# A change to a kernel

A Trainium2 kernel in Tile. Each change is traced through the code before it is run; then its result is given, and at the end why.

## The inputs

From the reference program:

~~~python
kernel_name = 'mk_adaln_d2_jaxref_r8_7e34f6'
~~~

The reference program's inputs, by name, type and shape:

~~~text
L0_attn_x: float32 [8, 256, 128]
L0_attn_W_qkv: float32 [128, 384]
L0_attn_b_qkv: float32 [384]
L0_attn_W_out: float32 [128, 128]
L0_attn_b_out: float32 [128]
L0_ffn_Wfc_s: float32 [128, 512]
L0_ffn_bfc_s: float32 [512]
L0_ffn_Wproj_s: float32 [512, 128]
L0_ffn_bproj_s: float32 [128]
L0_ffn_Wr: float32 [128, 8]
L0_ffn_Wfc: float32 [8, 128, 512]
L0_ffn_bfc: float32 [8, 512]
L0_ffn_Wproj: float32 [8, 512, 128]
L0_ffn_bproj: float32 [8, 128]
L0_c: float32 [8, 128]
L0_wmod: float32 [128, 768]
L1_attn_w_q: float32 [16, 64, 128]
L1_attn_w_k: float32 [16, 64, 128]
L1_attn_w_v: float32 [16, 64, 128]
L1_attn_w_o: float32 [128, 1024]
L1_ffn_gate_w: float32 [128, 16]
L1_ffn_gate_b: float32 [16]
L1_ffn_shared_wg: float32 [128, 64]
L1_ffn_shared_wu: float32 [128, 64]
L1_ffn_shared_wd: float32 [64, 128]
L1_ffn_experts_wg: float32 [16, 128, 64]
L1_ffn_experts_wu: float32 [16, 128, 64]
L1_ffn_experts_wd: float32 [16, 64, 128]
L1_c: float32 [8, 128]
L1_wmod: float32 [128, 768]
~~~

## The kernel

This version passes the check below. Parts that the changes do not touch are left out, as marked.

~~~python
import math
from contextlib import ExitStack
import concourse.bass as bass
import concourse.tile as tile
from concourse import mybir
from concourse.masks import make_causal_mask, make_identity
from concourse._compat import with_exitstack
F32 = mybir.dt.float32
BF16 = mybir.dt.bfloat16
AF = mybir.ActivationFunctionType
ALU = mybir.AluOpType
AX = mybir.AxisListType
P = 128
B, S = 8, 256
NT = B * S
TW = 512
NW = NT // TW
NTT = NT // P
H = 16
NG = H // 4
D0, D1 = 8, 64
E0, FC = 8, 4
E1, I1 = 16, 64
EPS = 1e-5
MASKED = -1e30
R_MIN, R_MAX = 1e-30, 1e20
@with_exitstack
def general_path(ctx: ExitStack, tc: tile.TileContext, i: dict, out: bass.AP):
    nc = tc.nc
    const = ctx.enter_context(tc.tile_pool(name="const", bufs=1))
    w1p = ctx.enter_context(tc.tile_pool(name="w1", bufs=1))
    xp = ctx.enter_context(tc.tile_pool(name="x", bufs=1))
    lnp = ctx.enter_context(tc.tile_pool(name="ln", bufs=2))
    small = ctx.enter_context(tc.tile_pool(name="small", bufs=4))
    ps = ctx.enter_context(tc.tile_pool(name="ps", bufs=1, space=bass.MemoryType.PSUM))
    def ps_a(shape, name):
        return ps.tile(shape, F32, tag="a", bufs=3, name=name)
    def ps_b(shape, name):
        return ps.tile(shape, F32, tag="b", bufs=2, name=name)
    def ps_c(shape, name):
        return ps.tile(shape, F32, tag="c", bufs=1, name=name)
    def ps_d(shape, name):
        return ps.tile(shape, F32, tag="d", bufs=2, name=name)
    turn = [0]
    def evacuate(dst, src):
        turn[0] += 1
        if turn[0] % 2:
            nc.vector.tensor_copy(dst, src)
        else:
            nc.scalar.copy(dst, src)
    def load(pool, name, eng):
        t = pool.tile(list(i[name].shape), F32, tag=name, name=name)
        eng.dma_start(out=t, in_=i[name])
        return t
    cT = [load(const, f"c{n}", nc.sync) for n in range(2)]
    x = []
    for w in range(NW):
        xw = xp.tile([P, TW], F32, tag=f"x{w}", name=f"x{w}")
        nc.sync.dma_start(out=xw, in_=i["x"][:, bass.ts(w, TW)])
        x.append(xw)
    h = [xp.tile([P, TW], F32, tag=f"h{w}", name=f"h{w}") for w in range(NW)]
    kb = [xp.tile([P, H * S], F32, tag=f"kb{n}", name=f"kb{n}") for n in range(2)]
    l0 = ExitStack()
    w0p = l0.enter_context(tc.tile_pool(name="w0", bufs=1))
# ... lines 65 to 69 left out
    ident = const.tile([P, P], F32, name="ident")
    make_identity(nc, ident)
    identb = const.tile([P, P], BF16, name="identb")
    nc.vector.tensor_copy(identb, ident)
    maskb = const.tile([P, P], BF16, name="maskb")
    make_causal_mask(nc, maskb, MASKED)
    eps = const.tile([P, 1], F32, name="eps")
    nc.vector.memset(eps, EPS)
    hm = const.tile([P, H], F32, name="hm")
    nc.gpsimd.memset(hm, 1.0)
    for base, cm, step in ((0, 1, -D0), (D0 - 1, -1, D0)):
        nc.gpsimd.affine_select(
            out=hm, in_=hm, compare_op=ALU.is_ge, fill=0.0, base=base,
            pattern=[[step, H]], channel_multiplier=cm,
        )
    rank = const.tile([P, E1], F32, name="rank")
# ... lines 86 to 88 left out
    wfc = w0p.tile([P, 1 + E0, FC * P], F32, name="wfc")
    wproj = w0p.tile([P, 1 + E0, FC, P], F32, name="wproj")
# ... lines 91 to 98 left out
    gate_b = w1p.tile([P, E1], F32, name="gate_b")
    nc.sync.dma_start(out=gate_b, in_=i["gate_b"].partition_broadcast(P))
    def modulation(n):
        sc = small.tile([P, B], F32, tag="sc", name=f"sc{n}")
        nc.scalar.activation(sc, cT[n], AF.Silu)
        mp = ps_c([P, 6, B], f"mp{n}")
        for k in range(6):
            nc.tensor.matmul(out=mp[:, k, :], lhsT=wmod[n][:, bass.ts(k, P)], rhs=sc, start=True, stop=True)
        md = const.tile([P, 6, B], F32, tag=f"md{n}", name=f"md{n}")
        nc.vector.tensor_copy(md, mp)
        for k in (1, 4):
            nc.vector.tensor_scalar_add(md[:, k, :], md[:, k, :], 1.0)
        for k in (2, 5):
            neg = small.tile([P, B], F32, tag="neg", name=f"neg{n}{k}")
            sign = small.tile([P, B], F32, tag="sign", name=f"sign{n}{k}")
            g = md[:, k, :]
            nc.vector.tensor_scalar(neg, g, -1.0, None, ALU.mult)
            nc.vector.tensor_scalar(sign, g, 0.0, 2.0, ALU.is_ge, ALU.mult)
            nc.vector.tensor_tensor(neg, neg, g, ALU.max)
            nc.vector.tensor_scalar(neg, neg, 0.25, None, ALU.max)
            nc.vector.scalar_tensor_tensor(g, sign, -1.0, neg, ALU.add, ALU.mult)
        return md
    md = [modulation(n) for n in range(2)]
    def layernorm(w, m, ks, kc, tag):
        nt = TW // P
        xt = ps_b([P, nt, P], f"xt{tag}")
        for j in range(nt):
            nc.tensor.transpose(xt[:, j, :], x[w][:, bass.ts(j, P)], ident)
        st = small.tile([P, nt, 6], F32, tag="st", name=f"st{tag}")
        mv = small.tile([P, nt, 2], F32, tag="mv", name=f"mv{tag}")
        for j in range(nt):
            nc.vector.bn_stats(st[:, j, :], xt[:, j, :])
            nc.vector.bn_aggr(mv[:, j, :], st[:, j, :])
        rstd = small.tile([P, nt, 1], F32, tag="rstd", name=f"rstd{tag}")
        nc.scalar.activation(rstd, mv[:, :, 1:2], AF.Sqrt, bias=eps)
        nc.vector.reciprocal(rstd, rstd)
        xn = lnp.tile([P, nt, P], F32, tag="xn", name=f"xn{tag}")
        for j in range(nt):
            nc.vector.tensor_scalar(xn[:, j, :], xt[:, j, :], mv[:, j, 0:1], rstd[:, j, :], ALU.subtract, ALU.mult)
        nt_ps = ps_b([P, TW], f"nt{tag}")
        for j in range(nt):
            nc.tensor.transpose(nt_ps[:, bass.ts(j, P)], xn[:, j, :], ident)
        for j in range(TW // S):
            b = w * (TW // S) + j
            c = bass.ts(j, S)
            nc.vector.tensor_scalar(
                h[w][:, c], nt_ps[:, c], m[:, kc, b : b + 1], m[:, ks, b : b + 1], ALU.mult, ALU.add
            )
    def batch_cols(tiles, b):
        return tiles[b * S // TW][:, bass.ds(b * S % TW, S)]
    def attention(pool, dh, project, scores, finish, layer):
        state = {}
        def stage_scores(b, g, part):
            if part == 0:
                state["sums", b, g] = small.tile([P, 8], F32, tag="sums", name=f"sums{layer}_{b}_{g}")
# ... lines 154 to 159 left out
            nm = small.tile([P, nh], F32, tag="nm", name=f"nm{tag}")
            nc.vector.tensor_reduce(nm, sc, AX.X, ALU.max, negate=True)
            pe = pool.tile([P, nh, nk], F32, tag="pe", bufs=3, name=f"pe{tag}")
# ... lines 163 to 169 left out
        def stage_transpose(b, g, part):
            tag = f"{layer}_{b}_{g}_{part}"
            pe = state.pop(("pe", b, g, part)).rearrange("p a k -> p (a k)")
            tp = ps_b([P, 4, P], f"tp{tag}")
            for j in range(4):
                nc.tensor.transpose(tp[:, j, :], pe[:, bass.ts(j, P)], ident)
            pt = pool.tile([P, 4, P], F32, tag="pt", bufs=3, name=f"pt{tag}")
            evacuate(pt, tp)
            state["pt", b, g, part] = pt
        def stage_values(b, g, part):
            pt = state.pop(("pt", b, g, part))
            v = state["v", b]
            if part == 0:
                state["o", b, g] = ps_c([P, 2, 4, dh], f"o{layer}_{b}_{g}")
                if g == 0:
                    state["osb", b] = pool.tile([P, 2, H, dh], F32, tag="osb", bufs=2, name=f"osb{layer}_{b}")
# ... lines 186 to 200 left out
            if part == 2:
                rs = small.tile([P, 2, 4, 1], F32, tag="rs", name=f"rs{layer}_{b}_{g}")
                sums = state.pop(("sums", b, g))
                nc.vector.reciprocal(rs.rearrange("p a k o -> p (a k o)"), sums)
                nc.vector.tensor_tensor(
                    state["osb", b][:, :, 4 * g : 4 * g + 4, :], state.pop(("o", b, g)),
                    rs.to_broadcast([P, 2, 4, dh]), ALU.mult,
                )
                if g == NG - 1:
                    finish(b, state.pop(("osb", b)))
        units = [(b, g, part) for b in range(B) for g in range(NG) for part in range(3)]
        state["v", 0] = project(0)
        for n in range(len(units) + 2):
            if n < len(units):
                b, g, part = units[n]
                stage_scores(b, g, part)
                if (g, part) == (1, 0) and b + 1 < B:
                    state["v", b + 1] = project(b + 1)
            if 1 <= n <= len(units):
                stage_transpose(*units[n - 1])
            if n >= 2:
                stage_values(*units[n - 2])
    def add_mask(sc, cols):
        n = sc.shape[1]
        nc.tensor.matmul(
            out=sc[:, :, cols], lhsT=identb, rhs=maskb.unsqueeze(1).to_broadcast([P, n, P]),
            start=False, stop=True,
        )
    def top2_weights(pool, p, ne, tag):
        shape = [P, NTT, ne]
        rk = rank[:, E1 - ne :].unsqueeze(1).to_broadcast(shape)
        work = pool.tile(shape, F32, tag="tw", name=f"tw{tag}")
        eq = pool.tile(shape, F32, tag="teq", name=f"teq{tag}")
        sel = pool.tile(shape, F32, tag="tsel", name=f"tsel{tag}")
        best = [pool.tile([P, NTT, 1], F32, tag=f"tb{k}", name=f"tb{k}{tag}") for k in range(2)]
        top = pool.tile([P, NTT, 1], F32, tag="ttop", name=f"ttop{tag}")
# ... lines 237 to 252 left out
    def router_logits(wr, ne, tag):
        lg = ps_c([P, NTT, ne], f"lg{tag}")
        for j in range(NTT):
            w, c = divmod(j * P, TW)
            nc.tensor.matmul(out=lg[:, j, :], lhsT=h[w][:, bass.ds(c, P)], rhs=wr, start=True, stop=True)
        return lg
    def gate_rows(pool, gates, tag):
        nt, ne = gates.shape[1], gates.shape[2]
        gm = pool.tile([P, nt, ne, P // ne], F32, tag="gm", bufs=2, name=f"gm{tag}")
        nc.gpsimd.tensor_copy(gm, gates.unsqueeze(3).to_broadcast([P, nt, ne, P // ne]))
        gp = ps_b([P, nt, P], f"gp{tag}")
        for j in range(nt):
            nc.tensor.transpose(gp[:, j, :], gm[:, j].rearrange("p a m -> p (a m)"), ident)
        return gp.rearrange("p a m -> p (a m)")
    for w in range(NW):
        layernorm(w, md[0], 0, 1, f"0a{w}")
    with tc.tile_pool(name="at0", bufs=2) as ap0:
        qT, kbd = {}, {}
        def project0(b):
            hb = batch_cols(h, b)
            qk = ps_d([P, 2, S], f"qk0_{b}")
            for k in range(2):
                nc.tensor.matmul(out=qk[:, k, :], lhsT=wqkv[:, bass.ts(k, P)], rhs=hb, start=True, stop=True)
            q = ap0.tile([P, S], F32, tag="q", name=f"q0_{b}")
            nc.vector.tensor_scalar(q, qk[:, 0, :], bqkv[:, 0:1], 1.0 / math.sqrt(D0), ALU.add, ALU.mult)
            k = ap0.tile([P, S], F32, tag="k", name=f"k0_{b}")
            nc.vector.tensor_scalar(k, qk[:, 1, :], bqkv[:, 1:2], None, ALU.add)
            kd = kb[b % 2].rearrange("p (n t) -> p n t", n=H)
            for n in range(H):
                nc.gpsimd.tensor_scalar(kd[:, n, :], k, hm[:, n : n + 1], 1.0, ALU.mult, ALU.mult)
            vp = ps_d([P, 2, P], f"vp0_{b}")
            for j in range(2):
                nc.tensor.matmul(
                    out=vp[:, j, :], lhsT=hb[:, bass.ts(j, P)], rhs=wqkv[:, bass.ts(2, P)], start=True, stop=True
                )
            v = ap0.tile([P, 2, P], F32, tag="v", name=f"v0_{b}")
            nc.vector.tensor_copy(v, vp)
            qT[b], kbd[b] = q, kd
            return v
        def scores0(sc, b, head, part):
            nh, nk = sc.shape[1], sc.shape[2]
            nc.tensor.matmul(
                out=sc, lhsT=qT[b][:, bass.ts(min(part, 1), P)], rhs=kbd[b][:, head : head + nh, 0:nk],
                start=True, stop=False,
            )
            add_mask(sc, bass.ds(nk - P, P))
        def finish0(b, osb):
            tp = ps_b([P, 2, P], f"ot0_{b}")
            for j in range(2):
                nc.tensor.transpose(tp[:, j, :], osb[:, j].rearrange("p n d -> p (n d)"), ident)
            aT = ap0.tile([P, S], F32, tag="aT", name=f"aT0_{b}")
            nc.vector.tensor_scalar(aT, tp.rearrange("p j t -> p (j t)"), bqkv[:, 2:3], None, ALU.add)
            y = ps_d([P, S], f"y0_{b}")
            nc.tensor.matmul(out=y, lhsT=wout, rhs=aT, start=True, stop=True)
            t = ap0.tile([P, S], F32, tag="t", name=f"t0_{b}")
            nc.vector.tensor_scalar(t, y, bout, md[0][:, 2, b : b + 1], ALU.add, ALU.mult)
            xb = batch_cols(x, b)
            nc.vector.tensor_tensor(xb, xb, t, ALU.add)
# ... lines 311 to 313 left out
    for w in range(NW):
        layernorm(w, md[0], 3, 4, f"0b{w}")
    with tc.tile_pool(name="ff0", bufs=2) as fp0, tc.tile_pool(name="rt0", bufs=1) as rp0:
        lg = router_logits(l0_wr, E0, "0")
        shape = [P, NTT, E0]
        pr = rp0.tile(shape, F32, name="pr0")
        red = rp0.tile([P, NTT, 1], F32, name="red0")
# ... lines 321 to 328 left out
        def ffn0_hidden(w, e):
            gb = None
            if e:
                gp = gate_rows(fp0, gates0[:, bass.ts(w, TW // P), e - 1 : e], f"0_{w}_{e}")
                gb = fp0.tile([P, TW], F32, tag="gb", name=f"gb0_{w}_{e}")
                nc.vector.tensor_copy(gb, gp)
            hs = fp0.tile([P, FC, TW], F32, tag="hs", name=f"hs0_{w}_{e}")
            for c in range(FC):
                hp = ps_a([P, TW], f"hp0_{w}_{e}_{c}")
                nc.tensor.matmul(out=hp, lhsT=wfc[:, e, bass.ts(c, P)], rhs=h[w], start=True, stop=True)
                nc.scalar.activation(hs[:, c, :], hp, AF.Gelu_apprx_tanh, bias=bfc[:, e, c : c + 1])
            return hs, gb
        def ffn0_project(w, e, hs, gb):
# ... lines 342 to 344 left out
            if e == 0:
                accs[w] = fp0.tile([P, TW], F32, tag="acc", name=f"acc0_{w}")
                nc.vector.tensor_scalar(accs[w], y, bproj[:, 0:1], None, ALU.add)
            else:
                t = fp0.tile([P, TW], F32, tag="t", name=f"tf0_{w}_{e}")
                nc.vector.scalar_tensor_tensor(t, y, bproj[:, e : e + 1], gb, ALU.add, ALU.mult)
                nc.vector.tensor_tensor(accs[w], accs[w], t, ALU.add)
            if e == E0:
                for j in range(TW // S):
# ... lines 354 to 357 left out
                    )
        jobs = [(w, e) for w in range(NW) for e in range(1 + E0)]
        ready = None
        for n in range(len(jobs) + 1):
            done, ready = ready, ffn0_hidden(*jobs[n]) if n < len(jobs) else None
            if n:
                ffn0_project(*jobs[n - 1], *done)
    l0.close()
    for w in range(NW):
        layernorm(w, md[1], 0, 1, f"1a{w}")
    NC1 = H // 2
    with tc.tile_pool(name="at1", bufs=2) as ap1:
        qT1 = {}
        kd1 = [k.rearrange("p (c n t) -> p c n t", c=NC1, n=2) for k in kb]
        def project1(b):
            hb = batch_cols(h, b)
            q = ap1.tile([P, NC1, S], F32, tag="q", name=f"q1_{b}")
            kd = kd1[b % 2]
            v = ap1.tile([P, 2, H * D1], F32, tag="v", name=f"v1_{b}")
            for c in range(0, NC1, 2):
                qp = ps_d([P, 2, S], f"qp1_{b}_{c}")
                for k in range(2):
                    nc.tensor.matmul(
                        out=qp[:, k, :], lhsT=w1["wq1"][:, bass.ts(c + k, P)], rhs=hb, start=True, stop=True
                    )
                nc.scalar.mul(q[:, c : c + 2, :], qp, 1.0 / math.sqrt(D1))
                kp = ps_d([P, 2, S], f"kp1_{b}_{c}")
                for k in range(2):
                    nc.tensor.matmul(
                        out=kp[:, k, :], lhsT=w1["wk1"][:, bass.ts(c + k, P)], rhs=hb, start=True, stop=True
                    )
                for k in range(2):
                    r = slice(k * D1, (k + 1) * D1)
                    evacuate(kd[r, c : c + 2, k, :], kp[r])
            for j in range(2):
                for k in range(2):
                    vp = ps_d([P, 512], f"vp1_{b}_{j}_{k}")
                    nc.tensor.matmul(
                        out=vp, lhsT=hb[:, bass.ts(j, P)], rhs=w1["wv1"][:, bass.ts(k, 512)], start=True, stop=True
                    )
                    evacuate(v[:, j, bass.ts(k, 512)], vp)
            qT1[b] = q
            return v
        def scores1(sc, b, head, part):
            nk = sc.shape[2]
            for k in range(sc.shape[1] // 2):
                c = head // 2 + k
                pair = sc[:, 2 * k : 2 * k + 2, :]
                nc.tensor.matmul(
                    out=pair, lhsT=qT1[b][:, c, bass.ts(min(part, 1), P)], rhs=kd1[b % 2][:, c, :, 0:nk],
                    start=True, stop=False,
                )
                add_mask(pair, bass.ds(nk - P, P))
        def finish1(b, osb):
            aT = ap1.tile([P, NC1, S], F32, tag="aT", name=f"aT1_{b}")
            for c in range(0, NC1, 2):
                tp = ps_b([P, 2, S], f"ot1_{b}_{c}")
                for k in range(2):
                    for j in range(2):
                        src = osb[:, j, 2 * (c + k) : 2 * (c + k) + 2, :].rearrange("p n d -> p (n d)")
                        nc.tensor.transpose(tp[:, k, bass.ts(j, P)], src, ident)
                evacuate(aT[:, c : c + 2, :], tp)
            y = ps_d([P, S], f"y1_{b}")
            for c in range(NC1):
                nc.tensor.matmul(out=y, lhsT=w1["wo1"][:, c, :], rhs=aT[:, c, :], start=(c == 0), stop=(c == NC1 - 1))
            xb = batch_cols(x, b)
            nc.vector.scalar_tensor_tensor(xb, y, md[1][:, 2, b : b + 1], xb, ALU.mult, ALU.add)
        attention(ap1, D1, project1, scores1, finish1, 1)
    for w in range(NW):
        layernorm(w, md[1], 3, 4, f"1b{w}")
    with tc.tile_pool(name="ff1", bufs=3) as fp1, tc.tile_pool(name="rt1", bufs=1) as rp1:
        lg = router_logits(w1["gate_w"], E1, "1")
        pr = rp1.tile([P, NTT, E1], F32, name="pr1")
# ... lines 431 to 433 left out
        NP = E1 // 2
        outs = {}
        def ffn1_hidden(w, p):
# ... lines 437 to 442 left out
            a = fp1.tile([m, TW], F32, tag="a", name=f"a1_{w}_{p}")
# ... lines 444 to 449 left out
        def ffn1_project(w, p, a):
# ... lines 451 to 454 left out
            if p == NP:
                t = fp1.tile([P, TW], F32, tag="t", name=f"tf1_{w}")
# ... lines 457 to 463 left out
                nc.sync.dma_start(out=out[:, bass.ts(w, TW)], in_=x[w])
        jobs = [(w, p) for w in range(NW) for p in range(NP + 1)]
        ready = None
        for n in range(len(jobs) + 1):
            done, ready = ready, ffn1_hidden(*jobs[n]) if n < len(jobs) else None
            if n:
                ffn1_project(*jobs[n - 1], done)
@with_exitstack
def fast_path(ctx: ExitStack, tc: tile.TileContext, i: dict, out: bass.AP, bad: bass.AP):
    nc = tc.nc
    const = ctx.enter_context(tc.tile_pool(name="const", bufs=1))
    w1p = ctx.enter_context(tc.tile_pool(name="w1", bufs=1))
    xp = ctx.enter_context(tc.tile_pool(name="x", bufs=1))
    lnp = ctx.enter_context(tc.tile_pool(name="ln", bufs=2))
    small = ctx.enter_context(tc.tile_pool(name="small", bufs=4))
    ps_scope = ExitStack()
    psp = {}
    def psum(name):
        psp["ps"] = ps_scope.enter_context(tc.tile_pool(name=f"ps{name}", bufs=1, space=bass.MemoryType.PSUM))
    psum("a")
    def ps_a(shape, name):
        return psp["ps"].tile(shape, F32, tag="a", bufs=3, name=name)
    def ps_b(shape, name):
        return psp["ps"].tile(shape, F32, tag="b", bufs=2, name=name)
    def ps_c(shape, name):
        return psp["ps"].tile(shape, F32, tag="c", bufs=1, name=name)
    def ps_d(shape, name):
        return psp["ps"].tile(shape, F32, tag="d", bufs=2, name=name)
    turn = [0]
    def evacuate(dst, src):
        turn[0] += 1
        if turn[0] % 2:
            nc.vector.tensor_copy(dst, src)
        else:
            nc.scalar.copy(dst, src)
    def load(pool, name, eng):
        t = pool.tile(list(i[name].shape), F32, tag=name, name=name)
        eng.dma_start(out=t, in_=i[name])
        return t
    cT = [load(const, f"c{n}", nc.sync) for n in range(2)]
    x = []
    for w in range(NW):
        xw = xp.tile([P, TW], F32, tag=f"x{w}", name=f"x{w}")
        nc.sync.dma_start(out=xw, in_=i["x"][:, bass.ts(w, TW)])
        x.append(xw)
    h = [xp.tile([P, TW], F32, tag=f"h{w}", name=f"h{w}") for w in range(NW)]
    sums = [xp.tile([P, B, S], F32, tag=f"sums{n}", name=f"sums{n}") for n in range(2)]
    good = [xp.tile([P, B * S], F32, tag=f"good{n}", name=f"good{n}") for n in range(2)]
    l0 = ExitStack()
    w0p = l0.enter_context(tc.tile_pool(name="w0", bufs=1))
# ... lines 514 to 516 left out
    wout = load(w0p, "wout", nc.gpsimd)
    bout = load(w0p, "bout", nc.gpsimd)
    ident = const.tile([P, P], F32, name="ident")
    make_identity(nc, ident)
    eps = const.tile([P, 1], F32, name="eps")
    nc.vector.memset(eps, EPS)
    hm = const.tile([P, H], F32, name="hm")
    nc.gpsimd.memset(hm, 1.0)
    for base, cm, step in ((0, 1, -D0), (D0 - 1, -1, D0)):
        nc.gpsimd.affine_select(
            out=hm, in_=hm, compare_op=ALU.is_ge, fill=0.0, base=base,
            pattern=[[step, H]], channel_multiplier=cm,
        )
    rank = const.tile([P, E1], F32, name="rank")
    for e in range(E1):
        nc.vector.memset(rank[:, e : e + 1], float(E1 - e))
    l0_wr = load(w0p, "wr", nc.sync)
    wfc = w0p.tile([P, 1 + E0, FC * P], F32, name="wfc")
    wproj = w0p.tile([P, 1 + E0, FC, P], F32, name="wproj")
    bfc = load(w0p, "bfc", nc.sync)
    bproj = load(w0p, "bproj", nc.sync)
    for n in range(0, 1 + E0, 3):
        nc.sync.dma_start(out=wfc[:, n : n + 3], in_=i["wfc"][:, n : n + 3])
        nc.sync.dma_start(out=wproj[:, n : n + 3], in_=i["wproj"][:, n : n + 3])
    w1 = {}
    for n in ("wq1", "wk1", "wv1", "wo1", "gate_w", "wg1", "wu1", "wd1", "wds1"):
        w1[n] = load(w1p, n, nc.sync)
    gate_b = w1p.tile([P, E1], F32, name="gate_b")
    nc.sync.dma_start(out=gate_b, in_=i["gate_b"].partition_broadcast(P))
    def modulation(n):
        sc = small.tile([P, B], F32, tag="sc", name=f"sc{n}")
        nc.scalar.activation(sc, cT[n], AF.Silu)
        mp = ps_c([P, 6, B], f"mp{n}")
        for k in range(6):
            nc.tensor.matmul(out=mp[:, k, :], lhsT=wmod[n][:, bass.ts(k, P)], rhs=sc, start=True, stop=True)
        md = const.tile([P, 6, B], F32, tag=f"md{n}", name=f"md{n}")
        nc.vector.tensor_copy(md, mp)
        for k in (1, 4):
            nc.vector.tensor_scalar_add(md[:, k, :], md[:, k, :], 1.0)
        for k in (2, 5):
            neg = small.tile([P, B], F32, tag="neg", name=f"neg{n}{k}")
            sign = small.tile([P, B], F32, tag="sign", name=f"sign{n}{k}")
            g = md[:, k, :]
            nc.vector.tensor_scalar(neg, g, -1.0, None, ALU.mult)
            nc.vector.tensor_scalar(sign, g, 0.0, 2.0, ALU.is_ge, ALU.mult)
            nc.vector.tensor_tensor(neg, neg, g, ALU.max)
            nc.vector.tensor_scalar(neg, neg, 0.25, None, ALU.max)
            nc.vector.scalar_tensor_tensor(g, sign, -1.0, neg, ALU.add, ALU.mult)
        return md
    md = [modulation(n) for n in range(2)]
    def layernorm(w, m, ks, kc, tag, ps_=None):
        ps_ = ps_ or ps_b
        nt = TW // P
        xt = ps_([P, nt, P], f"xt{tag}")
        for j in range(nt):
            nc.tensor.transpose(xt[:, j, :], x[w][:, bass.ts(j, P)], ident)
        st = small.tile([P, nt, 6], F32, tag="st", name=f"st{tag}")
        mv = small.tile([P, nt, 2], F32, tag="mv", name=f"mv{tag}")
        for j in range(nt):
            nc.vector.bn_stats(st[:, j, :], xt[:, j, :])
            nc.vector.bn_aggr(mv[:, j, :], st[:, j, :])
        rstd = small.tile([P, nt, 1], F32, tag="rstd", name=f"rstd{tag}")
        nc.scalar.activation(rstd, mv[:, :, 1:2], AF.Sqrt, bias=eps)
        nc.vector.reciprocal(rstd, rstd)
        xn = lnp.tile([P, nt, P], F32, tag="xn", name=f"xn{tag}")
        for j in range(nt):
            nc.vector.tensor_scalar(xn[:, j, :], xt[:, j, :], mv[:, j, 0:1], rstd[:, j, :], ALU.subtract, ALU.mult)
        nt_ps = ps_([P, TW], f"nt{tag}")
        for j in range(nt):
            nc.tensor.transpose(nt_ps[:, bass.ts(j, P)], xn[:, j, :], ident)
        for j in range(TW // S):
            b = w * (TW // S) + j
            c = bass.ts(j, S)
            nc.vector.tensor_scalar(
                h[w][:, c], nt_ps[:, c], m[:, kc, b : b + 1], m[:, ks, b : b + 1], ALU.mult, ALU.add
            )
    def batch_cols(tiles, b):
        return tiles[b * S // TW][:, bass.ds(b * S % TW, S)]
    def judge(n):
        r = sums[n].rearrange("p b q -> p (b q)")
        nc.gpsimd.tensor_scalar(good[n], r, R_MIN, 1.0, ALU.is_ge, ALU.mult)
        nc.gpsimd.tensor_scalar(r, r, R_MAX, 1.0, ALU.is_le, ALU.mult)
        nc.gpsimd.tensor_tensor(good[n], good[n], r, ALU.mult)
    def causal(pt):
        nc.gpsimd.affine_select(
            out=pt, in_=pt, compare_op=ALU.is_ge, fill=0.0, base=0,
            pattern=[[0, pt.shape[1]], [1, P]], channel_multiplier=-1,
        )
    def pipelined(units, scores, values, lag, also):
        for n in range(len(units) + lag):
            if n < len(units):
                scores(*units[n])
                also(n)
            if n >= lag:
                values(*units[n - lag])
    def top2_weights(pool, p, ne, tag):
        shape = [P, NTT, ne]
        rk = rank[:, E1 - ne :].unsqueeze(1).to_broadcast(shape)
        work = pool.tile(shape, F32, tag="tw", name=f"tw{tag}")
        eq = pool.tile(shape, F32, tag="teq", name=f"teq{tag}")
        sel = pool.tile(shape, F32, tag="tsel", name=f"tsel{tag}")
        best = [pool.tile([P, NTT, 1], F32, tag=f"tb{k}", name=f"tb{k}{tag}") for k in range(2)]
        top = pool.tile([P, NTT, 1], F32, tag="ttop", name=f"ttop{tag}")
        for k in range(2):
            src = p if k == 0 else work
            nc.vector.tensor_reduce(best[k], src, AX.X, ALU.max)
            nc.vector.tensor_tensor(eq, src, best[k].to_broadcast(shape), ALU.is_equal)
            nc.vector.tensor_tensor(eq, eq, rk, ALU.mult)
            nc.vector.tensor_reduce(top, eq, AX.X, ALU.max)
            dst = sel if k == 0 else eq
            nc.vector.tensor_tensor(dst, rk, top.to_broadcast(shape), ALU.is_equal)
            if k == 0:
                nc.vector.scalar_tensor_tensor(work, sel, -4.0, p, ALU.mult, ALU.add)
        nc.vector.tensor_tensor(sel, sel, eq, ALU.add)
        nc.vector.tensor_tensor(top, best[0], best[1], ALU.add)
        nc.vector.reciprocal(top, top)
        nc.vector.tensor_tensor(sel, sel, p, ALU.mult)
        nc.vector.tensor_tensor(sel, sel, top.to_broadcast(shape), ALU.mult)
        return sel
    def router_logits(wr, ne, tag):
        lg = ps_c([P, NTT, ne], f"lg{tag}")
        for j in range(NTT):
            w, c = divmod(j * P, TW)
            nc.tensor.matmul(out=lg[:, j, :], lhsT=h[w][:, bass.ds(c, P)], rhs=wr, start=True, stop=True)
        return lg
    def gate_rows(pool, gates, tag):
        nt, ne = gates.shape[1], gates.shape[2]
        gm = pool.tile([P, nt, ne, P // ne], F32, tag="gm", bufs=2, name=f"gm{tag}")
        nc.gpsimd.tensor_copy(gm, gates.unsqueeze(3).to_broadcast([P, nt, ne, P // ne]))
        gp = ps_b([P, nt, P], f"gp{tag}")
        for j in range(nt):
            nc.tensor.transpose(gp[:, j, :], gm[:, j].rearrange("p a m -> p (a m)"), ident)
        return gp.rearrange("p a m -> p (a m)")
    layernorm(0, md[0], 0, 1, "0a0")
    ps_scope.close()
    with (
        tc.tile_pool(name="at0", bufs=2) as ap0,
        tc.tile_pool(name="ps0", bufs=2, space=bass.MemoryType.PSUM) as pp,
    ):
        jm = ap0.tile([P, 4], F32, bufs=1, name="jm")
        nc.vector.tensor_reduce(jm, hm.rearrange("p (g j) -> p j g", j=4), AX.X, ALU.add)
        oh = ap0.tile([P, 4, 32], F32, bufs=1, name="oh")
        nc.vector.memset(oh, 0.0)
        vm = [ap0.tile([P, 2, H, 32], F32, tag=f"vm{n}", bufs=1, name=f"vm{n}") for n in range(3)]
# ... lines 661 to 664 left out
        bv = ap0.tile([P, P], F32, bufs=1, name="bv")
        nc.sync.dma_start(out=bv, in_=i["bv"].partition_broadcast(P))
        st0 = {}
        def project0(b):
            hb = batch_cols(h, b)
            qk = pp.tile([P, 2, S], F32, tag="p", name=f"qk0_{b}")
            for k in range(2):
                nc.tensor.matmul(out=qk[:, k, :], lhsT=wqkv[:, bass.ts(k, P)], rhs=hb, start=True, stop=True)
            q = ap0.tile([P, S], F32, tag="q", name=f"q0_{b}")
            nc.vector.tensor_scalar(q, qk[:, 0, :], bqkv[:, 0:1], 1.0 / math.sqrt(D0), ALU.add, ALU.mult)
            k = ap0.tile([P, S], F32, tag="k", name=f"k0_{b}")
            nc.vector.tensor_scalar(k, qk[:, 1, :], bqkv[:, 1:2], None, ALU.add)
            qm = ap0.tile([P, 4, S], F32, tag="qm", name=f"qm0_{b}")
            for j in range(4):
                nc.gpsimd.tensor_scalar(qm[:, j, :], q, jm[:, j : j + 1], 1.0, ALU.mult, ALU.mult)
            vp = pp.tile([P, 2, P], F32, tag="p", name=f"vp0_{b}")
            for j in range(2):
                nc.tensor.matmul(
                    out=vp[:, j, :], lhsT=hb[:, bass.ts(j, P)], rhs=wqkv[:, bass.ts(2, P)], start=True, stop=True
                )
            v = vm[b % 3].rearrange("p k (g j) m -> p (k g) j m", j=4)
            vs = vp.rearrange("p k (g j d) -> p (k g) j d", j=4, d=D0)
            bs = bv.rearrange("p (g j d) -> p g j d", j=4, d=D0)
            for j in range(4):
                for n in range(2):
                    nc.vector.tensor_tensor(
                        v[:, bass.ts(n, 4), j, bass.ts(j, D0)], vs[:, bass.ts(n, 4), j, :], bs[:, :, j, :], ALU.add
                    )
            st0["qkv", b] = qm, k, vm[b % 3]
        def scores0(b, u):
            qm, k, v = st0["qkv", b]
            pt = ap0.tile([P, 4, 512], F32, tag="pt", bufs=4, name=f"pt0_{b}_{u}")
            cols = bass.ts(u // 2, P)
            for half in range(2):
                sc = pp.tile([P, 2, 512], F32, tag="s", name=f"sc0_{b}_{u}_{half}")
                for n in range(2):
                    r = bass.ts(2 * half + n, 32)
                    rhs = qm[r, bass.ts(u, 2), :] if u < 2 else qm[r, :, P:]
                    nc.tensor.matmul(
                        out=sc[:, n, :].rearrange("p (a q) -> p a q", q=rhs.shape[2]), lhsT=k[r, cols], rhs=rhs,
                        start=True, stop=True,
                    )
                nc.scalar.activation(pt[:, bass.ts(half, 2), :], sc, AF.Exp)
                w = pt[:, bass.ts(half, 2), :].rearrange("p g q -> p (g q)")
                if u < 2:
                    causal(w.rearrange("p (a q) -> p a q", q=S)[:, :, 0:P])
                else:
                    causal(w.rearrange("p (a q) -> p a q", q=P))
            st0["pt", b, u] = pt
        def values0(b, u):
            v = st0["qkv", b][2]
            pt = st0.pop(("pt", b, u))
            if u == 0:
                st0["o", b] = pp.tile([P, 2, S], F32, tag="o", name=f"o0_{b}")
            o = st0["o", b]
            for what in range(2):
                for n in range(2 if u < 2 else 4):
                    j = 2 * u + n if u < 2 else n
                    for g in range(4):
                        lhsT = v[:, u // 2, 4 * g + j, :] if what == 0 else oh[:, j, :]
                        q = bass.ds(0, S) if u < 2 else bass.ds(P, P)
                        rhs = pt[:, g, bass.ts(n, S if u < 2 else P)]
                        nc.tensor.matmul(
                            out=o[bass.ts(g, 32), what, q], lhsT=lhsT, rhs=rhs,
                            start=(u == 0 and what == 0 and n == 0), stop=(u == 2 and n == 3),
                            skip_group_check=True,
                        )
            if u == 2:
                normalise0(b, st0.pop(("o", b)))
        def normalise0(b, o):
            r = sums[0][:, b, :]
            nc.vector.reciprocal(r, o[:, 1, :])
            aT = ap0.tile([P, S], F32, tag="aT", name=f"aT0_{b}")
            nc.vector.tensor_tensor(aT, o[:, 0, :], r, ALU.mult)
            st0["aT", b] = aT
        def finish0(b):
            aT = st0.pop(("aT", b))
            y = pp.tile([P, S], F32, tag="p", name=f"y0_{b}")
            nc.tensor.matmul(out=y, lhsT=wout, rhs=aT, start=True, stop=True)
            t = ap0.tile([P, S], F32, tag="t", name=f"t0_{b}")
            nc.vector.tensor_scalar(t, y, bout, md[0][:, 2, b : b + 1], ALU.add, ALU.mult)
            xb = batch_cols(x, b)
            nc.vector.tensor_tensor(xb, xb, t, ALU.add)
        def ps_ln(shape, name):
            return pp.tile(shape, F32, tag="p", name=name)
        def also0(n):
            b, u = divmod(n, 3)
            if u == 0 and b + 1 < B:
                project0(b + 1)
            if u == 1 and b % 2 == 0 and b + 2 < B:
                layernorm(b // 2 + 1, md[0], 0, 1, f"0a{b // 2 + 1}", ps_ln)
            if u == 2 and b:
                finish0(b - 1)
                if b % 2 == 0:
                    layernorm(b // 2 - 1, md[0], 3, 4, f"0b{b // 2 - 1}", ps_ln)
        project0(0)
        pipelined([(b, u) for b in range(B) for u in range(3)], scores0, values0, 2, also0)
        finish0(B - 1)
        layernorm(NW - 1, md[0], 3, 4, f"0b{NW - 1}", ps_ln)
    psum("b")
    with tc.tile_pool(name="ff0", bufs=2) as fp0, tc.tile_pool(name="rt0", bufs=1) as rp0:
        lg = router_logits(l0_wr, E0, "0")
        shape = [P, NTT, E0]
        pr = rp0.tile(shape, F32, name="pr0")
        red = rp0.tile([P, NTT, 1], F32, name="red0")
        nc.vector.tensor_reduce(red, lg, AX.X, ALU.max)
        nc.vector.tensor_tensor(pr, lg, red.to_broadcast(shape), ALU.subtract)
        nc.scalar.activation(pr, pr, AF.Exp)
        nc.vector.tensor_reduce(red, pr, AX.X, ALU.add)
        nc.vector.reciprocal(red, red)
        nc.vector.tensor_tensor(pr, pr, red.to_broadcast(shape), ALU.mult)
        gates0 = top2_weights(rp0, pr, E0, "0")
        accs = {}
        def ffn0_hidden(w, e):
            gb = None
            if e:
                gp = gate_rows(fp0, gates0[:, bass.ts(w, TW // P), e - 1 : e], f"0_{w}_{e}")
                gb = fp0.tile([P, TW], F32, tag="gb", name=f"gb0_{w}_{e}")
                nc.vector.tensor_copy(gb, gp)
            hs = fp0.tile([P, FC, TW], F32, tag="hs", name=f"hs0_{w}_{e}")
            for c in range(FC):
                hp = ps_a([P, TW], f"hp0_{w}_{e}_{c}")
                nc.tensor.matmul(out=hp, lhsT=wfc[:, e, bass.ts(c, P)], rhs=h[w], start=True, stop=True)
                nc.scalar.activation(hs[:, c, :], hp, AF.Gelu_apprx_tanh, bias=bfc[:, e, c : c + 1])
            return hs, gb
        def ffn0_project(w, e, hs, gb):
            y = ps_d([P, TW], f"yf0_{w}_{e}")
            for c in range(FC):
                nc.tensor.matmul(out=y, lhsT=wproj[:, e, c, :], rhs=hs[:, c, :], start=(c == 0), stop=(c == FC - 1))
            if e == 0:
                accs[w] = fp0.tile([P, TW], F32, tag="acc", name=f"acc0_{w}")
                nc.vector.tensor_scalar(accs[w], y, bproj[:, 0:1], None, ALU.add)
            else:
                t = fp0.tile([P, TW], F32, tag="t", name=f"tf0_{w}_{e}")
                nc.vector.scalar_tensor_tensor(t, y, bproj[:, e : e + 1], gb, ALU.add, ALU.mult)
                nc.vector.tensor_tensor(accs[w], accs[w], t, ALU.add)
            if e == E0:
                for j in range(TW // S):
                    b = w * (TW // S) + j
                    xb = batch_cols(x, b)
                    nc.vector.scalar_tensor_tensor(
                        xb, accs[w][:, bass.ts(j, S)], md[0][:, 5, b : b + 1], xb, ALU.mult, ALU.add
                    )
        jobs = [(w, e) for w in range(NW) for e in range(1 + E0)]
        ready = None
        for n in range(len(jobs) + 1):
            done, ready = ready, ffn0_hidden(*jobs[n]) if n < len(jobs) else None
            if n:
                ffn0_project(*jobs[n - 1], *done)
            if n == 2:
                judge(0)
            if n < len(jobs) and jobs[n][0] and jobs[n][1] == 1:
                w = jobs[n][0] - 1
                layernorm(w, md[1], 0, 1, f"1a{w}")
    layernorm(NW - 1, md[1], 0, 1, f"1a{NW - 1}")
    l0.close()
    ps_scope.close()
    NC1 = H // 2
    with (
        tc.tile_pool(name="at1", bufs=2) as ap1,
        tc.tile_pool(name="rd1", bufs=2, space=bass.MemoryType.DRAM) as dp1,
        tc.tile_pool(name="ps1", bufs=2, space=bass.MemoryType.PSUM) as pp,
    ):
        on = ap1.tile([P, 4, 32], F32, bufs=1, name="on")
        nc.vector.memset(on, 0.0)
        for n in range(4):
            nc.vector.memset(on[:, n, bass.ts(n, 8)], 1.0)
        st1 = {}
        def project1(b, part):
            hb = batch_cols(h, b)
            if part == 0:
                st1["q", b] = ap1.tile([P, NC1, S], F32, tag="q", name=f"q1_{b}")
                st1["k", b] = ap1.tile([P, NC1, S], F32, tag="k", name=f"k1_{b}")
                st1["v", b] = ap1.tile([P, 2, H * D1], F32, tag="v", name=f"v1_{b}")
            c = bass.ts(part, 2)
            for what in ("q", "k"):
                ps_ = pp.tile([P, 2, S], F32, tag="p", name=f"{what}p1_{b}_{part}")
                for n in range(2):
                    nc.tensor.matmul(
                        out=ps_[:, n, :], lhsT=w1[f"w{what}1"][:, bass.ts(2 * part + n, P)], rhs=hb,
                        start=True, stop=True,
                    )
                evacuate(st1[what, b][:, c, :], ps_)
            j, k = divmod(part, 2)
            vp = pp.tile([P, 512], F32, tag="p", name=f"vp1_{b}_{part}")
            nc.tensor.matmul(
                out=vp, lhsT=hb[:, bass.ts(j, P)], rhs=w1["wv1"][:, bass.ts(k, 512)], start=True, stop=True
            )
            evacuate(st1["v", b][:, j, bass.ts(k, 512)], vp)
        blocks = ((0, slice(0, S), slice(0, S)), (1, slice(S, 384), slice(P, S)))
        def scores1(b, u):
            q, k = st1["q", b], st1["k", b]
            for c in (2 * u, 2 * u + 1):
                sc = pp.tile([P, 2, 512], F32, tag="s", name=f"sc1_{b}_{c}")
                pt = ap1.tile([P, 2, 384], F32, tag="pt", bufs=4, name=f"pt1_{b}_{c}")
                for kb, cols, qs in blocks:
                    for n in range(2):
                        r = bass.ts(n, D1)
                        nc.tensor.matmul(
                            out=sc[:, n, cols], lhsT=k[r, c, bass.ts(kb, P)], rhs=q[r, c, qs], start=True, stop=True
                        )
                nc.scalar.activation(pt, sc[:, :, 0:384], AF.Exp, scale=1.0 / math.sqrt(D1))
                for n in range(2):
                    w = pt[:, n, :].rearrange("p (a q) -> p a q", q=P)
                    causal(w[:, 0:3:2, :])
                st1["pt", b, c] = pt
        def values1(b, u):
            v = st1["v", b]
            if u == 0:
                st1["s", b] = pp.tile([P, S], F32, tag="sum", bufs=1, name=f"sum1_{b}")
                st1["ou", b] = ap1.tile([P, NC1, S], F32, tag="ou", name=f"ou1_{b}")
            s = st1["s", b]
            o = pp.tile([P, 2, S], F32, tag="o", bufs=1, name=f"o1_{b}_{u}")
            pts = [st1.pop(("pt", b, 2 * u + m)) for m in range(2)]
            for m in range(2):
                for kb, cols, qs in blocks:
# ... lines 881 to 885 left out
            for kb, cols, qs in blocks:
                for m in range(2):
                    for n in range(2):
                        nc.tensor.matmul(
                            out=s[bass.ts(2 * m + n, 32), qs], lhsT=on[:, u, :], rhs=pts[m][:, n, cols],
                            start=(kb == 0 and u == 0), stop=(kb == 1 and u == 3), skip_group_check=True,
                        )
            evacuate(st1["ou", b][:, bass.ts(u, 2), :], o)
            if u == 3:
                r = sums[1][:, b, :]
                nc.vector.reciprocal(r, s)
                if b == B - 1:
                    return
                rd = dp1.tile([4, 4, S], F32, tag="rd", name=f"rd1_{b}")
                for m in range(4):
                    nc.sync.dma_start(out=rd[m], in_=r[32 * m : 32 * m + 32 : 8, :])
                rb = ap1.tile([P, NC1, S], F32, tag="rb", name=f"rb1_{b}")
                for n in range(2):
                    for e in range(2):
                        nc.sync.dma_start(
                            out=rb[bass.ts(n, D1), e::2, :], in_=rd[2 * e + n].partition_broadcast(D1)
                        )
                st1["rb", b] = rb
        def finish1(b):
            aT = st1.pop(("ou", b))
            nc.vector.tensor_tensor(aT, aT, st1.pop(("rb", b)), ALU.mult)
            y = pp.tile([P, S], F32, tag="p", name=f"y1_{b}")
            for c in range(NC1):
                nc.tensor.matmul(out=y, lhsT=w1["wo1"][:, c, :], rhs=aT[:, c, :], start=(c == 0), stop=(c == NC1 - 1))
            xb = batch_cols(x, b)
            nc.vector.scalar_tensor_tensor(xb, y, md[1][:, 2, b : b + 1], xb, ALU.mult, ALU.add)
        sel = ap1.tile([P, 4, 2, 2, D1], F32, bufs=1, name="sel")
        nc.gpsimd.memset(sel, 0.0)
        nc.gpsimd.affine_select(
            out=sel, in_=sel, compare_op=ALU.not_equal, fill=1.0, base=0,
            pattern=[[-8, 4], [-64, 2], [-32, 2], [0, D1]], channel_multiplier=1,
        )
        def finish1_last(b):
            aT = st1.pop(("ou", b))
            for u in range(4):
                rp = pp.tile([P, 2, S], F32, tag="p", name=f"rp1_{u}")
                for m in range(2):
                    nc.tensor.matmul(
                        out=rp[:, m, :], lhsT=sel[:, u, m].rearrange("p n d -> p (n d)"), rhs=sums[1][:, b, :],
                        start=True, stop=True,
                    )
                nc.vector.tensor_tensor(aT[:, bass.ts(u, 2), :], aT[:, bass.ts(u, 2), :], rp, ALU.mult)
            y = pp.tile([P, S], F32, tag="o", bufs=1, name="y1_last")
            for c in range(NC1):
                nc.tensor.matmul(out=y, lhsT=w1["wo1"][:, c, :], rhs=aT[:, c, :], start=(c == 0), stop=(c == NC1 - 1))
            xb = batch_cols(x, b)
            nc.vector.scalar_tensor_tensor(xb, y, md[1][:, 2, b : b + 1], xb, ALU.mult, ALU.add)
        def ps_ln(shape, name):
            return pp.tile(shape, F32, tag="p", name=name)
        def also1(n):
            b, u = divmod(n, 4)
            if b + 1 < B:
                project1(b + 1, u)
            if u == 2 and b:
                finish1(b - 1)
            if u == 3 and b and b % 2 == 0:
                layernorm(b // 2 - 1, md[1], 3, 4, f"1b{b // 2 - 1}", ps_ln)
        for part in range(4):
            project1(0, part)
        pipelined([(b, u) for b in range(B) for u in range(4)], scores1, values1, 1, also1)
        finish1_last(B - 1)
        layernorm(NW - 1, md[1], 3, 4, f"1b{NW - 1}", ps_ln)
    psum("c")
    with tc.tile_pool(name="ff1", bufs=3) as fp1, tc.tile_pool(name="rt1", bufs=1) as rp1:
        lg = router_logits(w1["gate_w"], E1, "1")
        pr = rp1.tile([P, NTT, E1], F32, name="pr1")
        nc.vector.tensor_tensor(pr, lg, gate_b.unsqueeze(1).to_broadcast([P, NTT, E1]), ALU.add)
        nc.scalar.activation(pr, pr, AF.Sigmoid)
        gates1 = top2_weights(rp1, pr, E1, "1")
        NP = E1 // 2
        outs = {}
        def ffn1_hidden(w, p):
            m = P if p < NP else I1
            cols = bass.ds(p * P, m)
            g = ps_a([m, TW], f"g1_{w}_{p}")
            nc.tensor.matmul(out=g, lhsT=w1["wg1"][:, cols], rhs=h[w], start=True, stop=True)
            u = ps_d([m, TW], f"u1_{w}_{p}")
            nc.tensor.matmul(out=u, lhsT=w1["wu1"][:, cols], rhs=h[w], start=True, stop=True)
            a = fp1.tile([m, TW], F32, tag="a", name=f"a1_{w}_{p}")
            nc.scalar.activation(a, g, AF.Silu)
            nc.vector.tensor_tensor(a, a, u, ALU.mult)
            if p < NP:
                gp = gate_rows(fp1, gates1[:, bass.ts(w, TW // P), 2 * p : 2 * p + 2], f"1_{w}_{p}")
                nc.vector.tensor_tensor(a, a, gp, ALU.mult)
            return a
        def ffn1_project(w, p, a):
            if p == 0:
                outs[w] = ps_c([P, TW], f"of1_{w}")
            wd = w1["wd1"][:, p, :] if p < NP else w1["wds1"]
            nc.tensor.matmul(out=outs[w], lhsT=wd, rhs=a, start=(p == 0), stop=(p == NP))
            if p == NP:
                t = fp1.tile([P, TW], F32, tag="t", name=f"tf1_{w}")
                nc.vector.tensor_tensor(t, h[w], outs[w], ALU.add)
                for j in range(TW // S):
                    b = w * (TW // S) + j
                    xb = batch_cols(x, b)
                    nc.vector.scalar_tensor_tensor(
                        xb, t[:, bass.ts(j, S)], md[1][:, 5, b : b + 1], xb, ALU.mult, ALU.add
                    )
                nc.sync.dma_start(out=out[:, bass.ts(w, TW)], in_=x[w])
        jobs = [(w, p) for w in range(NW) for p in range(NP + 1)]
        ready = None
        for n in range(len(jobs) + 1):
            done, ready = ready, ffn1_hidden(*jobs[n]) if n < len(jobs) else None
            if n:
                ffn1_project(*jobs[n - 1], done)
            if n == 2:
                judge(1)
    red = small.tile([P, 1], F32, tag="red", bufs=1, name="good_red")
    nc.gpsimd.tensor_tensor(good[0], good[0], good[1], ALU.mult)
    nc.vector.tensor_reduce(red, good[0], AX.X, ALU.min)
    ones = small.tile([P, 1], F32, tag="ones", bufs=1, name="good_ones")
# ... lines 1003 to 1007 left out
def adaln_two_layers(tc: tile.TileContext, i: dict, out: bass.AP):
    nc = tc.nc
    with tc.tile_pool(name="flag", bufs=1) as fp:
        bad = fp.tile([1, 1], mybir.dt.int32, name="bad")
        with tc.manual_schedule(engines={mybir.EngineType.PE}):
            fast_path(tc, i, out, bad)
        redo = nc.values_load(bad[0:1, 0:1], min_val=0, max_val=1, skip_runtime_bounds_check_because="a comparison")
        with tc.If(redo > 0):
            general_path(tc, i, out)
def _laid_out(a):
    import numpy as np
    def chunks(m):
        return m.reshape(-1, P, m.shape[1]).transpose(1, 0, 2)
    def with_shared(shared, experts):
        return np.concatenate([shared[None], experts], axis=0)
    wfc = with_shared(a["L0_ffn_Wfc_s"], a["L0_ffn_Wfc"])
    wproj = with_shared(a["L0_ffn_Wproj_s"], a["L0_ffn_Wproj"])
# ... lines 1025 to 1055 left out
def kernel(**inputs):
# ... lines 1057 to 1061 left out
    args = {
        k: nc.dram_tensor(f"in_{k}_dram", v.shape, mybir.dt.from_np(v.dtype), kind="ExternalInput").ap()
        for k, v in laid.items()
    }
    out = nc.dram_tensor("out_0_dram", (P, NT), F32, kind="ExternalOutput").ap()
    with tile.TileContext(nc) as tc:
        adaln_two_layers(tc, args, out)
    r = _run(nc, [{f"in_{k}_dram": v for k, v in laid.items()}], core_ids=[0])
    return _np.ascontiguousarray(r.results[0]["out_0_dram"].T).reshape(B, S, P)
~~~

## The check

Each version is built for the chip and then run in the instruction-level simulator with its race detector on. The run must end, and the outputs must be finite and agree with the reference within bounds. A version can fail by a data race, a semaphore race, a deadlock, NaN or inf, wrong values, a read of memory that it has not written, or a refusal by the build. The simulator fills memory that was never written with NaN and refuses most reads of bytes that still belong to an earlier tile. Tile gives a tile its slot at its first write; tiles of one tag take their slots in the order in which the code first writes them, while other ready work may be reordered; a deadlock over slots is found when the kernel is built.

## Change 1, to the kernel above

~~~diff
--- before.py
+++ after.py
@@ -564,8 +564,17 @@
             nc.vector.scalar_tensor_tensor(g, sign, -1.0, neg, ALU.add, ALU.mult)
         return md
     md = [modulation(n) for n in range(2)]
-    def layernorm(w, m, ks, kc, tag, ps_=None):
+    def layernorm(*args):
+        for step in layernorm_steps(*args):
+            step()
+    def layernorm_steps(w, m, ks, kc, tag, ps_=None):
         ps_ = ps_ or ps_b
+        xn = []
+        return (
+            lambda: xn.append(normalise(w, tag, ps_)),
+            lambda: modulate(w, m, ks, kc, tag, ps_, xn[0]),
+        )
+    def normalise(w, tag, ps_):
         nt = TW // P
         xt = ps_([P, nt, P], f"xt{tag}")
         for j in range(nt):
@@ -581,6 +590,9 @@
         xn = lnp.tile([P, nt, P], F32, tag="xn", name=f"xn{tag}")
         for j in range(nt):
             nc.vector.tensor_scalar(xn[:, j, :], xt[:, j, :], mv[:, j, 0:1], rstd[:, j, :], ALU.subtract, ALU.mult)
+        return xn
+    def modulate(w, m, ks, kc, tag, ps_, xn):
+        nt = TW // P
         nt_ps = ps_([P, TW], f"nt{tag}")
         for j in range(nt):
             nc.tensor.transpose(nt_ps[:, bass.ts(j, P)], xn[:, j, :], ident)
@@ -751,12 +763,15 @@
             b, u = divmod(n, 3)
             if u == 0 and b + 1 < B:
                 project0(b + 1)
+            if st0["ln"]:
+                st0["ln"].pop(0)()
             if u == 1 and b % 2 == 0 and b + 2 < B:
-                layernorm(b // 2 + 1, md[0], 0, 1, f"0a{b // 2 + 1}", ps_ln)
+                st0["ln"] += layernorm_steps(b // 2 + 1, md[0], 0, 1, f"0a{b // 2 + 1}", ps_ln)
             if u == 2 and b:
                 finish0(b - 1)
                 if b % 2 == 0:
-                    layernorm(b // 2 - 1, md[0], 3, 4, f"0b{b // 2 - 1}", ps_ln)
+                    st0["ln"] += layernorm_steps(b // 2 - 1, md[0], 3, 4, f"0b{b // 2 - 1}", ps_ln)
+        st0["ln"] = []
         project0(0)
         pipelined([(b, u) for b in range(B) for u in range(3)], scores0, values0, 2, also0)
         finish0(B - 1)
@@ -815,7 +830,10 @@
                 judge(0)
             if n < len(jobs) and jobs[n][0] and jobs[n][1] == 1:
                 w = jobs[n][0] - 1
-                layernorm(w, md[1], 0, 1, f"1a{w}")
+                steps = layernorm_steps(w, md[1], 0, 1, f"1a{w}")
+                steps[0]()
+            if n < len(jobs) and jobs[n][0] and jobs[n][1] == 2:
+                steps[1]()
     layernorm(NW - 1, md[1], 0, 1, f"1a{NW - 1}")
     l0.close()
     ps_scope.close()
@@ -941,10 +959,13 @@
             b, u = divmod(n, 4)
             if b + 1 < B:
                 project1(b + 1, u)
+            if st1["ln"]:
+                st1["ln"].pop(0)()
             if u == 2 and b:
                 finish1(b - 1)
-            if u == 3 and b and b % 2 == 0:
-                layernorm(b // 2 - 1, md[1], 3, 4, f"1b{b // 2 - 1}", ps_ln)
+                if b % 2 == 0:
+                    st1["ln"] += layernorm_steps(b // 2 - 1, md[1], 3, 4, f"1b{b // 2 - 1}", ps_ln)
+        st1["ln"] = []
         for part in range(4):
             project1(0, part)
         pipelined([(b, u) for b in range(B) for u in range(4)], scores1, values1, 1, also1)
~~~

### Trace

1. Hunks in order.
- Hunk 1: `layernorm` becomes a wrapper over `layernorm_steps`, which returns two lambdas and passes `xn` through a list.
- Hunk 2: the body is cut into `normalise` (PSUM `xt`, `st`, `mv`, `rstd`, `xn`) and `modulate` (PSUM `nt_ps`, writes `h[w]`).
- Hunk 3: in `also0` a list `st0["ln"]` holds steps. One step is popped per call, after `project0` and before the appends. It touches tag "p" of `pp`, tag "xn" and `h`.
- Hunk 4: in the ffn0 loop the first step is issued at job (w, 1) and the second at (w, 2). It touches tag "b" and `h[w-1]`.
- Hunk 5: in `also1` there is the same list; 1b steps are appended at u == 2 and popped in later calls.

2. Hunk 1: does the closure hand the right tile over? `lambda: xn.append(normalise(w, tag, ps_))` runs first, and `modulate(..., xn[0])` runs second. `xn` is a fresh list for each call, and `w`, `tag`, `ps_` are bound per call, so no late binding crosses two layernorms. `ps_ = ps_ or ps_b` is executed before the lambdas are made. The wrapper runs both steps in order, so `layernorm(0, md[0], 0, 1, "0a0")` is unchanged. Closed by `step()` inside the loop over the tuple.

3. Hunk 2: are all names defined in both halves? `modulate` needs `nt`, and it has its own `nt = TW // P`, which is 4. It needs `m`, `ks`, `kc`, `h`, `ident`, all of which are in scope or passed. `normalise` needs `x`, `small`, `lnp`, `eps`, `ident`. The operands keep their engines and memories: transposes go to PSUM, and vector instructions read PSUM and write SBUF. Nothing here is newly illegal.

4. Hunk 3: does the list exist, and does `+=` accept a tuple? `st0["ln"] = []` stands before `project0(0)` and before `pipelined`, so the first `also0` call finds it. A list extended by a tuple with `+=` is valid. No missing-key fault.

5. Hunk 3, first trips by hand. `pipelined` calls `scores(*units[n])` and then `also(n)`.
- n=0 (b=0, u=0): `project0(1)`; list empty.
- n=1 (b=0, u=1): list empty at the pop test; then `layernorm_steps(1, md[0], 0, 1, "0a1", ps_ln)` is appended, two steps.
- n=2 (b=0, u=2): the pop runs `normalise(1, ...)`; b is 0, so there is no finish.
- n=3 (b=1, u=0): `if u == 0 and b + 1 < B: project0(b + 1)` runs first, as `project0(2)`. Only then does `st0["ln"].pop(0)()` run `modulate(1, ...)`.

6. Question: which `h` does `project0(2)` read? `hb = batch_cols(h, b)` gives `tiles[2 * 256 // 512]`, that is `h[1]`, columns 0 to 255. Its matmuls use `rhs=hb` for q and k, and `lhsT=hb[:, bass.ts(j, P)]` for v. The writers of `h[1]` up to that point in the trace must be found.

7. Writers of `h` in `fast_path`: only the last loop of `modulate`, `h[w][:, c]`. Before n=3 the only call of it is for w=0, from `layernorm(0, md[0], 0, 1, "0a0")`. The one for w=1 is issued later in the same `also0(3)` call. So the matmuls of `project0(2)` are traced against a tile that has had no write. In the version before the change, `layernorm(1, ...)` ran whole at n=1, two calls ahead of the read.

8. Can anything still put the write in front? Dependencies follow the order in which accesses are traced: a read that comes first gives the later write a write-after-read edge, which keeps that write behind the read. The PE is also under `tc.manual_schedule(engines={mybir.EngineType.PE})`, and the transposes into `nt_ps` that feed the write are issued after the `project0(2)` matmuls. `h[1]` is the single tile of tag `h1` and has no earlier occupant to supply bytes. Even if old contents were present, they would not be the normalised x. The reordering does not rescue the read.

9. Middle trips.
- n=7 (b=2, u=1) appends 0a2.
- n=8 pops its `normalise`, then runs `finish0(1)` and appends 0b0.
- n=9 (b=3, u=0) runs `project0(4)`, which reads `h[2]`, and then pops the 0a2 `modulate`.
- n=13 appends 0a3, n=14 runs its first step, and n=15 runs `project0(6)` on `h[3]` before its `modulate`.

All three later windows repeat the fault, so it is no edge case.

10. Remaining accesses of hunk 3: does 0b clobber a live h? 0b0 is queued at n=8 after `finish0(1)`, its steps run at n=10 and n=11, and `h[0]` was last read by `project0(1)` at n=0. The last one in the list, 0b2, is queued at n=20 and popped at n=21 and n=22. The list is empty before n=23, so no step is lost, and 0b3 is the direct call after `finish0(B - 1)`.

11. Hunk 4: is `steps` bound, and is x complete? At job (w, 1) the loop has already projected (w-1, 8), one trip earlier, so x[w-1] is final. Jobs run e = 0 to 8, so (w, 2) always follows (w, 1). `h[w-1]` is overwritten only after the hidden matmuls of w-1 were issued. Tag "b" has two slots, and `gate_rows` between the steps takes one whose reader `gb` follows at once; `xt` is consumed inside `normalise`. This hunk stands.

12. Hunk 5: 1b0 is appended at b=2, u=2 after `finish1(1)`, and popped at u=3 and then at b=3, u=0. It writes `h[0]`, which `project1(0)` and `project1(1)` read long before. 1b2 is queued at n=26 and done at n=28 of 32. At those points `project1` reads h[b // 2] or a later one, never the tile being rewritten. This hunk stands too.

13. Left-out lines (`values1`, `top2_weights`, part of the at0 setup) do not touch `h[1]` between n=1 and n=3 in any printed call path; the verdict rests on the printed order.

14. Weighing: one fault, certain on every schedule and met first at n=3: the q, k and v matmuls of batch 2 consume `h[1]` before anything has written it. How it surfaces is less certain: a refused read of unwritten memory is the direct form, while a slot never given before the read could show as a build-time deadlock, or NaN could flow on. The forecast is a failure by a read of memory that was never written.

Verdict before the run: it reads memory that it has not written, or goes out of bounds (chance of passing: 3 in 100).

### Result

The version read memory that it had not written, or went out of bounds.

~~~text
RuntimeError: Attempt to read data for sbuf tensor h1_92 (id: 14) accessed memory that's uninitialized
~~~

## Trying a fix

Step 7, on the order in step 5, found this. The message's sbuf tensor `h1_92` (id 14) carries the name of the `h1` tile, `h[1]`, read uninitialized by `project0(2)`. A repair must pop the queued `modulate` first; step 9's windows are mended by the same move.

~~~diff
--- before.py
+++ after.py
@@ -762,8 +762,8 @@
         def also0(n):
             b, u = divmod(n, 3)
+            if st0["ln"]:
+                st0["ln"].pop(0)()
             if u == 0 and b + 1 < B:
                 project0(b + 1)
-            if st0["ln"]:
-                st0["ln"].pop(0)()
             if u == 1 and b % 2 == 0 and b + 2 < B:
                 st0["ln"] += layernorm_steps(b // 2 + 1, md[0], 0, 1, f"0a{b // 2 + 1}", ps_ln)
~~~

At n=3, 9 and 15 `modulate` now writes `h[1]`, `h[2]` and `h[3]` before `project0(2)`, `project0(4)` and `project0(6)` read them. The two steps stay in separate calls. Tag "p" keeps two slots, and each `xt` is consumed before `nt_ps` needs one; no tile is added. The 0b steps still follow their `finish0` calls and drain by n=22. The remaining risk is a slot deadlock or a fault in the later hunks, which the early stop hid. Chance of passing: 93 in 100.

The patched version passed the check.

The pass confirms that popping the queue before `project0` cures the fault; both steps still run in separate calls. The moved pop changes the order only at n=3, 9 and 15: the queue is empty at the other `project0` calls, and at n=21, where it holds 0b2, no `project0` is called. The forecast slot deadlock did not occur. Hunks 4 and 5 ran only with the rest, and the patched version was not run on a chip.

## Why change 1 failed

Deciding rule: Tile derives its edges from the order in which accesses are traced, so a read traced first keeps the later write behind it. Before the change, the whole `layernorm` in an odd step of `also0` stood ahead of the next `project0` call.

A chip would be harmed (not run): batches 2, 4 and 6 would be projected from whatever bytes SBUF held. `judge` tests only whether the reciprocals lie in a range, so plausible garbage need not trigger `general_path`.

The trace in hindsight. Steps 6 and 7 decided it, and both hold.

Step 9 is false in "All three later windows repeat the fault": only two later windows exist, n=9 and n=15. Three is the total with n=3.

The result settles step 14's doubt: the program was built and the read was refused, so no deadlock over slots came first. The patched version passed, so no second fault that the check finds was hidden behind the first. Step 13 rested on left-out lines, which neither run contradicts.

To carry over. When a call that writes a tile is split into queued steps, run the queue by hand to each trip where a read needs the new bytes, and check that the step which writes them has been popped by then, in an earlier trip or above the reading call in the same one.
